# Start-up reordered: loads split over more semaphores, x loaded in quarters, and low-part and first-score work moved from the GpSimd to the Vector engine

A Trainium2 kernel in raw Bass, reviewed for correctness before it was run.

## The reference

~~~python
import numpy as np
import jax
import jax.numpy as jnp
def _softmax(x, axis=-1):
    return jax.nn.softmax(x, axis=axis)
def _gelu(x):
    return jax.nn.gelu(x, approximate=True)
def _silu(x):
    return jax.nn.silu(x)
def _sigmoid(x):
    return jax.nn.sigmoid(x)
def _layernorm(x, axis=-1, eps=1e-05):
    m = jnp.mean(x, axis=axis, keepdims=True)
    v = jnp.var(x, axis=axis, keepdims=True)
    return (x - m) / jnp.sqrt(v + eps)
def _scatter_add(tgt, idx, src, axis=0):
    return tgt.at[idx].add(src)
def _segment_sum(src, seg, n):
    return jax.ops.segment_sum(src, seg, n)
kernel_name = 'mk_adj_resnorm_d2_adj_r2_8384bf'
def setup_inputs(seed: int=0):
    np.random.seed(seed)
    _w = jnp.asarray
    def _rec_inputs():
        import jax
        import jax.numpy as jnp
        _gk = jax.random.key(seed)
        x = -0.0005207 + 1.001 * jax.random.normal(jax.random.fold_in(_gk, 1), (8, 2048, 64), jnp.float32)
        _w = (1.0 + jnp.arange(2048, dtype=jnp.float32)) ** (-0.5)
        _w = _w / _w.mean()
        _pij = jnp.clip(0.00390625 * _w[:, None] * _w[None, :], 0.0, 1.0)
        _a = jax.random.uniform(jax.random.fold_in(_gk, 2), (2048, 2048)) < _pij
        adj = _a.astype(jnp.int32)
        return (x, adj)
    x, adj = _rec_inputs()
    def _L0_gnn_setup():
        import jax, jax.numpy as jnp
        import numpy as np
        B, N, FIN, FOUT = (8, 2048, 64, 64)
        NEG_SLOPE = 0.01
        key = jax.random.key(seed)
        k1, k2, k3, k4, k5 = jax.random.split(key, 5)
        inp = jax.random.normal(k1, (B, N, FIN), dtype=jnp.float32)
        adj = jax.random.randint(k2, (N, N), 0, 2, dtype=jnp.int32)
        W_w = jax.random.normal(k3, (FOUT, FIN), dtype=jnp.float32) * (1.0 / np.sqrt(FIN))
        W_b = jax.random.normal(k4, (FOUT,), dtype=jnp.float32) * 0.01
        a = jax.random.normal(k5, (2 * FOUT, N), dtype=jnp.float32) * (1.414 / np.sqrt(2 * FOUT + N))
        return {'inp': inp, 'adj': adj, 'W_w': W_w, 'W_b': W_b, 'a': a}
    _L0_gnn_all = _L0_gnn_setup()
    _L0_gnn_in = {k: v for k, v in _L0_gnn_all.items() if k in ('W_w', 'W_b', 'a')}
    del _L0_gnn_all
    def _L1_gnn_setup():
        import jax, jax.numpy as jnp
        import numpy as np
        NEG = -1e+16
        LN_EPS = 1e-05
        def _gat_layer(h, mask, b):
            scores = jnp.einsum('...nd,...md->...nm', h, h)
            scores = jnp.where(mask, scores, NEG)
            attn = jax.nn.softmax(scores, axis=-1)
            return jnp.einsum('...nm,...md->...nd', attn, h) + b
        key = jax.random.key(seed)
        ks = jax.random.split(key, 6)
        B, N, C, H, D = (8, 1024, 64, 4, 64)
        x = jax.random.normal(ks[0], (B, N, C), dtype=jnp.float32)
        graph = jax.random.randint(ks[1], (N, N), 0, 2, dtype=jnp.int32)
        bnd_h = float(np.sqrt(6.0 / (C + D)))
        Wh = jax.random.uniform(ks[2], (H, D, C), jnp.float32, -bnd_h, bnd_h)
        bh = jnp.zeros((H, D), jnp.float32)
        bnd_o = float(np.sqrt(6.0 / (H * D + D)))
        Wo = jax.random.uniform(ks[3], (D, H * D), jnp.float32, -bnd_o, bnd_o)
        bo = jnp.zeros((D,), jnp.float32)
        gamma = jnp.ones((D,), jnp.float32)
        beta = jnp.zeros((D,), jnp.float32)
        return {'x': x, 'graph': graph, 'Wh': Wh, 'bh': bh, 'Wo': Wo, 'bo': bo, 'gamma': gamma, 'beta': beta}
    _L1_gnn_all = _L1_gnn_setup()
    _L1_gnn_in = {k: v for k, v in _L1_gnn_all.items() if k in ('Wh', 'bh', 'Wo', 'bo', 'gamma', 'beta')}
    del _L1_gnn_all
    return {'x': x, 'adj': adj, 'L0_gnn_W_w': _L0_gnn_in['W_w'], 'L0_gnn_W_b': _L0_gnn_in['W_b'], 'L0_gnn_a': _L0_gnn_in['a'], 'L1_gnn_Wh': _L1_gnn_in['Wh'], 'L1_gnn_bh': _L1_gnn_in['bh'], 'L1_gnn_Wo': _L1_gnn_in['Wo'], 'L1_gnn_bo': _L1_gnn_in['bo'], 'L1_gnn_gamma': _L1_gnn_in['gamma'], 'L1_gnn_beta': _L1_gnn_in['beta']}
def reference(x, adj, L0_gnn_W_w, L0_gnn_W_b, L0_gnn_a, L1_gnn_Wh, L1_gnn_bh, L1_gnn_Wo, L1_gnn_bo, L1_gnn_gamma, L1_gnn_beta):
    import jax
    import jax.numpy as jnp
    def _L0_gnn_ref(inp, adj, W_w, W_b, a):
        import jax, jax.numpy as jnp
        import numpy as np
        B, N, FIN, FOUT = (8, 2048, 64, 64)
        NEG_SLOPE = 0.01
        h = jnp.einsum('bnf,of->bno', inp, W_w) + W_b
        h = h.at[:, 0, :].set(0.0)
        mask = (adj[1:, :] > 0).astype(h.dtype)
        neigh = jnp.einsum('ji,bjf->bif', mask, h[:, :N - 1, :])
        s = jnp.einsum('bif,fi->bi', h, a[:FOUT]) + jnp.einsum('bif,fi->bi', neigh, a[FOUT:])
        s = s.at[:, 0].set(0.0)
        hsum = h.sum(axis=1)
        h_prime = s[:, :, None] * hsum[:, None, :]
        return jnp.where(h_prime >= 0, h_prime, NEG_SLOPE * h_prime)
    def _L1_gnn_ref(x, graph, Wh, bh, Wo, bo, gamma, beta):
        import jax, jax.numpy as jnp
        import numpy as np
        NEG = -1e+16
        LN_EPS = 1e-05
        def _gat_layer(h, mask, b):
            scores = jnp.einsum('...nd,...md->...nm', h, h)
            scores = jnp.where(mask, scores, NEG)
            attn = jax.nn.softmax(scores, axis=-1)
            return jnp.einsum('...nm,...md->...nd', attn, h) + b
        B, N, C = x.shape
        H, D, _ = Wh.shape
        mask = graph + jnp.eye(N, dtype=graph.dtype) > 0
        h = jnp.einsum('bnc,hdc->bhnd', x, Wh)
        out_h = _gat_layer(h, mask[None, None], bh[None, :, None, :])
        cat = jnp.transpose(out_h, (0, 2, 1, 3)).reshape(B, N, H * D)
        z = jax.nn.leaky_relu(cat, negative_slope=0.2)
        h2 = jnp.einsum('bnk,dk->bnd', z, Wo)
        out2 = _gat_layer(h2, mask[None], bo)
        z2 = jax.nn.leaky_relu(out2, negative_slope=0.2)
        mu = jnp.mean(z2, axis=-1, keepdims=True)
        var = jnp.mean(jnp.square(z2 - mu), axis=-1, keepdims=True)
        out = (z2 - mu) * jax.lax.rsqrt(var + LN_EPS) * gamma + beta
        return out
    x = _layernorm(x + _L0_gnn_ref(x, adj, L0_gnn_W_w, L0_gnn_W_b, L0_gnn_a), axis=-1)
    x = _layernorm(x + _L1_gnn_ref(x, adj, L1_gnn_Wh, L1_gnn_bh, L1_gnn_Wo, L1_gnn_bo, L1_gnn_gamma, L1_gnn_beta), axis=-1)
    return x
_drawn_inputs = setup_inputs
def setup_inputs(seed=0):
    import zlib
    import numpy as np
    out = dict(_drawn_inputs(seed))
    spreads = {'L1_gnn_bh': (0.0, 0.1),
     'L1_gnn_bo': (0.0, 0.1),
     'L1_gnn_gamma': (1.0, 0.2),
     'L1_gnn_beta': (0.0, 0.1)}
    factors = {}
    for name, (base, spread) in spreads.items():
        noise = np.random.default_rng([zlib.crc32(name.encode()), seed]).standard_normal(out[name].shape)
        drawn = base * np.exp(spread * noise) if base else spread * noise
        out[name] = jnp.asarray(drawn.astype(out[name].dtype))
    for name, factor in factors.items():
        out[name] = (out[name] * factor).astype(out[name].dtype)
    return out
~~~

## The kernel before

This version passed the check below.

Parts that the change does not touch are left out, as marked.

~~~python
from contextlib import ExitStack, contextmanager
import concourse.bass as bass
from concourse import mybir
ALU = mybir.AluOpType
ACT = mybir.ActivationFunctionType
AX = mybir.AxisListType
F32 = mybir.dt.float32
F16 = mybir.dt.float16
BF16 = mybir.dt.bfloat16
I32 = mybir.dt.int32
U32 = mybir.dt.uint32
P = 128
B, N, D = 8, 2048, 64
H = 4
NT = N // P
BD = B * D
BANK = 512
SCALE = 32768.0
MASKED_SCORE = 1e16
EPS = 1e-5
LAYER1 = B * H
INSTANCES = LAYER1 + B
OPERAND_DMAS = 4
G = 4
UNITS = B * NT // G
FLUSH = 8
NORM_FLUSH = 9
LOG_SCALE = 10.397207708399179
HALF = NT // 2 * D
def build(nc, x, adj, w0, b0, a, wh, bh, wo, bo, gamma, beta, out):
    ctx = ExitStack()
    with ctx:
        def sb(name, shape, dt):
            return ctx.enter_context(nc.sbuf_tensor(name, shape, dt))
        def dram(name, shape, dt):
            return nc.dram_tensor(name, shape, dt, kind="Internal").ap()
        made = {}
        def sem(name):
            if name not in made:
                made[name] = ctx.enter_context(nc.semaphore(name))
# ... lines 41 to 99 left out
        ps = ctx.enter_context(nc.psum_tensor("ps", [P, 8, BANK], F32))
        block = ctx.enter_context(nc.Block())
        def pair(ap):
            return ap.rearrange("p (b c) -> p b c", c=D)
        def unrolled(eng, step, first, count, pause=None, whole=False):
            second = first == LAYER1
            def run(i, p, fresh=False):
# ... lines 107 to 130 left out
        def strided(eng, first, end, by):
            with eng.Fori(first // by, end // by) as i:
                yield i * by
        def col(ap, i, w=1):
            return ap[:, i * w:(i + 1) * w] if isinstance(i, int) else ap[:, bass.ts(i, w)]
        def gate(eng, name):
# ... lines 137 to 176 left out
        def centred(i):
            return a_work[i % 2][:, 2, :] if i // 2 % 2 == 0 else work2[:, i % 2, :]
        def adj_tile(k):
            return (k + 1) % NT
        def adjacent(t, i):
            return mask[:, t * N + i * P:t * N + (i + 1) * P]
        def high_bank(half):
            return ps[:, 4 + half, :].bitcast(BF16)
# ... lines 185 to 198 left out
        def over_features(ap):
            return ap.rearrange("p (t o) -> p t o", o=1).to_broadcast([P, NT, D])
        def parameter(k):
            return rows[:, k:k + 1, :].to_broadcast([P, NT, D])
        def x1_of(b):
            return col(xs, b, NT * D)
        def y_of(b):
            return (hi_lo[:, 0].bitcast(F32), lo_hi[:, 0].bitcast(F32), v_parts[:, 0].bitcast(F32), operands[:, 2, 1].bitcast(F32),
                    hi_lo[:, 1].bitcast(F32), lo_hi[:, 1].bitcast(F32), outs[:, 0], outs[:, 1])[b]
        def sum_of(b):
            return ps[:, 2 * b:2 * b + 2, :].rearrange("p a n -> p (a n)") if b < 4 else x1_of(b)
        def ln_of(k, b):
            return ln[:, k, b * NT:(b + 1) * NT]
        def squares(b):
            return scores[:, 0, b % 2 * NT * D:(b % 2 + 1) * NT * D]
        def group_at(back, lag, second):
            if back(lag) and back(lag)[2] % 4 == 3:
                old, held, tt = back(lag)
                return old, held, tt // 4, (old - (LAYER1 if second else 0)) * 4 + tt // 4 + 1
            return None
        def group_bank(k):
            return ps[:, 6 + k % 2, 0:4 * D]
        def group_out(held, k):
            return outs[:, held, k * 4 * D:(k + 1) * 4 * D]
        def group_squares(k):
            return operands[:, 2, 0, k % 2 * 8 * D:(k % 2 + 1) * 8 * D].bitcast(F32)
        def over_four(ap):
            return ap.rearrange("p (t o) -> p t o", o=1).to_broadcast([P, 4, D])
        def once(eng, made, n):
            eng.wait_ge(sem(f"n_{made}"), n)
        @block.sync
        def _(sp):
            sp.dma_start(w_nat[0:D, 0:D], w0).then_inc(sem("weights_loaded"), 16)
            sp.dma_start(w_nat[:, D:3 * D].rearrange("p (k c) -> p k c", k=2),
                         wh.rearrange("(k h) d c -> (h d) k c", k=2)).then_inc(sem("weights_loaded"), 16)
            sp.dma_start(w_nat[0:D, 3 * D:7 * D], wo).then_inc(sem("weights_loaded"), 16)
            sp.dma_start(bh_rows[:, :, :].rearrange("p h d -> p (h d)"),
                         bh.rearrange("h d -> (h d)").rearrange("(o n) -> o n", o=1).to_broadcast([P, H * D])).then_inc(sem("weights_loaded"), 16)
            sp.dma_start(a_in, a).then_inc(sem("weights_loaded"), 16)
            sp.wait_ge(sem("twice_cleared"), 1)
            for k in range(2):
                sp.dma_start(w0_twice[k * D:(k + 1) * D, k * D:(k + 1) * D], w0).then_inc(sem("weights_loaded"), 16)
                sp.dma_start(w0_twice[k * D:(k + 1) * D, P + k:P + k + 1], b0.rearrange("(c o) -> c o", o=1)).then_inc(sem("weights_loaded"), 16)
            for k, row in enumerate((b0, bo, gamma, beta)):
                sp.dma_start(rows[:, k, :], row.rearrange("(o c) -> o c", o=1).to_broadcast([P, D])).then_inc(sem("weights_loaded"), 16)
            def load_x(half):
                for b in range(B):
                    w = slice(half * NT // 2 * D, (half + 1) * NT // 2 * D)
                    sp.dma_start(x1_of(b)[:, w], x[b].rearrange("(p t) c -> p (t c)", t=NT)[:, w]).then_inc(sem(f"x_loaded{half}"), 16)
            def load_adj(k):
                t = adj_tile(k)
                sp.dma_start(adj_slots[k % 3], adj.rearrange("(p t) m -> p (t m)", t=NT)[:, t * N:(t + 1) * N]).then_inc(sem(f"adj_loaded{k % 3}"), 16)
            load_x(0)
            for k in range(3):
                load_adj(k)
            load_x(1)
            for k in range(3, NT):
                sp.wait_ge(sem("mask_made"), k - 2)
                load_adj(k)
                if k == 12:
                    sp.wait_ge(sem("lo_made"), NT)
                    sp.wait_ge(sem("shift_cleared"), 1)
                    sp.wait_ge(sem("hi_made"), NT)
                    for lo, hi in ((0, 112), (112, 127)):
                        sp.dma_start(shifted[lo + 1:hi + 1, 0:BD], h_hi[lo:hi, (NT - 1) * BD:NT * BD]).then_inc(sem("shifted_in"), 16)
                        sp.dma_start(shifted[lo + 1:hi + 1, BD:2 * BD], h_lo[lo:hi, (NT - 1) * BD:NT * BD]).then_inc(sem("shifted_in"), 16)
            def store_h(b, w):
                sp.wait_ge(sem("p1_lo"), b * 4 + w + 1)
                sp.dma_start(h_d[:, b * H:(b + 1) * H, w * G * P:(w + 1) * G * P] if isinstance(b, int) else
                             h_d[:, bass.ts(b, H), w * G * P:(w + 1) * G * P],
                             h_parts(w).rearrange("p (h n) -> p h n", h=H)).then_inc(sem(f"h_stored{w}"), 16)
            def store_hT(b, w):
                sp.wait_ge(sem("p1_hT_a"), b * 4 + w + 1)
                sp.wait_ge(sem("p1_hT_b"), b * 4 + w + 1)
                sp.dma_start((hT_d[b * H * P:(b + 1) * H * P, w * G * P:(w + 1) * G * P] if isinstance(b, int) else
# ... lines 274 to 281 left out
            def load_part(i, parity, k):
                s = sem(f"operands{parity}")
                if k == 3:
                    sp.dma_start(v_parts[:, parity, :], h_d[:, i, :] if isinstance(i, int) else h_d[:, bass.ds(i, 1), :]).then_inc(s, 16)
                    return
                to, row, at, rows_ = ((hi_lo, 0, 0, P), (lo_hi, 0, D, D), (lo_hi, D, 0, D))[k]
                at = i * P + at
                sp.dma_start(to[row:row + rows_, parity, :],
                             hT_d[at:at + rows_, :] if isinstance(i, int) else hT_d[bass.ds(at, rows_), :]).then_inc(s, 16)
            for w in range(4):
# ... lines 292 to 390 left out
            for b in (0, 1, 2, 3, 4, 5, 7, 6):
                once(sp, f"done{b}", 1)
                sp.dma_start(out[b].rearrange("(p t) c -> p (t c)", t=NT), x1_of(b)).then_inc(sem("out_stored"), 16)
            sp.wait_ge(sem("out_stored"), 16 * B)
        @block.gpsimd
        def _(pool):
            pool.memset(w0_twice, 0.0).then_inc(sem("twice_cleared"), 1)
            pool.memset(ident[:, :], 0.0).then_inc(sem("pool_const"), 1)
            pool.memset(node_on[:, :], 1.0).then_inc(sem("pool_const"), 1)
            pool.memset(half_neg[:, :], -0.5).then_inc(sem("pool_const"), 1)
            pool.memset(w0T2[:, :], 0.0).then_inc(sem("w0T2_cleared"), 1)
            pool.memset(shifted[0:1, :], 0.0).then_inc(sem("shift_cleared"), 1)
            pool.wait_ge(sem("pool_const"), 3)
            pool.affine_select(out=ident[:, :], in_=ident[:, :], compare_op=ALU.not_equal, fill=1.0,
                               base=0, pattern=[[-1, P]], channel_multiplier=1).then_inc(sem("pool_const"), 1)
            pool.memset(node_on[0:1, 0:1], 0.0).then_inc(sem("pool_const"), 1)
            pool.wait_ge(sem("pool_const"), 5)
            pool.tensor_copy(ident16[:, :], ident[:, :]).then_inc(sem("pool_const"), 1)
            pool.tensor_copy(ident_h[:, :], ident[:, :]).then_inc(sem("pool_const"), 1)
            pool.tensor_scalar(off_diagonal[:, :], ident[:, :], -1.0, 1.0, ALU.mult, ALU.add).then_inc(sem("off_made"), 1)
            pool.tensor_copy(node_h[:, :], node_on[:, 0:2]).then_inc(sem("node_made"), 1)
            for k in range(NT):
                pool.wait_ge(sem(f"x_loaded{k // 8}"), 16 * B)
                pool.wait_ge(sem("hi_made"), k + 1)
                remainder = pool.tensor_tensor(pair(col(h_lo, k, BD)), x_btc[:, :, k, :], pair(col(h_hi, k, BD)), ALU.subtract)
                if k == 0:
                    remainder.then_inc(sem("first_lo"), 1)
                    pool.wait_ge(sem("first_lo"), 1)
                    pool.memset(h_lo[0:1, 0:BD], 0.0).then_inc(sem("lo_made"), 1)
                else:
                    remainder.then_inc(sem("lo_made"), 1)
            pool.wait_ge(sem("a_copied"), 4)
            for k in range(NT):
                since(pool, sem("s1_made"), k - 1)
                pool.tensor_tensor(pair(work[:, k % 2, :]), x_btc[:, :, k, :], aT[:, k:k + 1, 0:D].to_broadcast([P, B, D]),
                                   ALU.mult).then_inc(sem("s1_prod"), 1)
            for i in range(NT):
                w = slice(i % 2 * B, (i % 2 + 1) * B)
                pool.wait_ge(sem("a_var"), i + 1)
                since(pool, sem("x1_done"), i - 1)
                pool.tensor_tensor(small[:, 3, w], small[:, 2, w], half_neg[:, 0:B], ALU.pow).then_inc(sem("a_rstd"), 1)
            pool.wait_ge(sem("x1_done"), NT)
            def part_step(k, u):
                since(pool, sem("p1_xT"), k - 1)
                gate(pool, "pool")
                x1 = col(xs, k, G * D).rearrange("p (s c) -> p s c", s=G)
                pool.tensor_copy(x_parts(u)[:, :, 0, :], x1).then_inc(sem("x1_hi"), 1)
                pool.wait_ge(sem("x1_hi"), k + 1)
                gate(pool, "pool")
                pool.tensor_tensor(x_parts(u)[:, :, 1, :], x1, x_parts(u)[:, :, 0, :], ALU.subtract).then_inc(sem("x1_lo"), 1)
            pool.tensor_copy(bias.rearrange("p (b h) d -> p b (h d)", h=H),
                             bh_rows[:, :, :].rearrange("p (o h) d -> p o (h d)", o=1).to_broadcast([P, B, H * D])).then_inc(sem("bias_made"), 1)
            def mask_step(t):
                m = col(mask, t, N)
                pool.tensor_scalar(m, m, -1.0, MASKED_SCORE, ALU.add, ALU.mult).then_inc(sem("mask_scaled"), 1)
                pool.wait_ge(sem("mask_scaled"), t + 1)
                gate(pool, "pool")
                d = mask[:, t * (N + P):t * (N + P) + P]
                pool.tensor_tensor(d, d, off_diagonal[:, :], ALU.mult).then_inc(sem("mask_ready"), 1)
            for t in range(NT):
                part_step(2 * t, 0)
                part_step(2 * t + 1, 1)
                mask_step(t)
            def tile_step(g, i, t, p, back, second):
                u = 1 - t % 2
                if back(1):
                    pool.wait_ge(sem("exp_done"), g)
                    gate(pool, "pool")
                    for half in range(2):
                        if back(3):
                            pool.wait_ge(sem(f"low_turned{half}{u}"), turns(g - 3, u))
                            gate(pool, "pool")
                        w = slice(half * N // 2, (half + 1) * N // 2)
                        pool.tensor_tensor(low[:, u, w], probs[:, u, w], high[:, u, w], ALU.subtract).then_inc(sem(f"low{half}"), 1)
            unrolled(pool, tile_step, 0, LAYER1)
            with pool.Fori(0, B) as b:
                pool.tensor_tensor(by_tile(x1_of(b)), by_tile(x1_of(b)), parameter(3), ALU.add).then_inc(sem("beta_added"), 1)
            unrolled(pool, tile_step, LAYER1, B)
            def scale_y(b):
                if b < 6:
                    pool.wait_ge(sem(f"y_loaded{b}"), 16)
                once(pool, "root", 1 if b < 7 else 2)
                pool.tensor_tensor(by_tile(y_of(b)), by_tile(y_of(b)), over_features(ln_of(2, b)), ALU.mult).then_inc(sem("n_scaled"), 1)
            for b in range(B):
                scale_y(b)
        @block.tensor
        def _(pe):
            pe.wait_ge(sem("pool_const"), 7)
            for _ in range(123):
                pe.transpose(banks16(7, 1)[:, 0:P], ident_h[:, :], ident_h[:, :])
            pe.wait_ge(sem("weights_loaded"), 16 * 13)
            pe.transpose(ps[0:D, 0, 0:D], w_nat[0:D, 0:D], ident[0:D, 0:D])
            for k in range(2):
                pe.transpose(ps[0:D, 0, D + k * P:D + (k + 1) * P], w_nat[:, D + k * D:D + (k + 1) * D], ident[:, :])
            for k in range(H):
                last = pe.transpose(ps[0:D, 1, k * D:(k + 1) * D], w_nat[0:D, 3 * D + k * D:3 * D + (k + 1) * D], ident[0:D, 0:D])
            last.then_inc(sem("weights_turned"), 1)
            for t in range(NT):
                a_t = a_in.rearrange("f (p t) -> f t p", t=NT)[:, t, :]
                pe.matmul(ps[:, 2 + t // 4, t % 4 * P:(t % 4 + 1) * P], a_t, w0_twice[:, 0:P], start=True, stop=True)
                turned = pe.matmul(ps[:, 6, 2 * t:2 * t + 2], a_t, w0_twice[:, P:P + 2], start=True, stop=True)
            turned.then_inc(sem("a_turned"), 1)
            pe.wait_ge(sem("weights_copied"), 2)
            pe.wait_ge(sem("w16_lo"), 4)
            pe.wait_ge(sem("a_copied"), 4)
            pe.wait_ge(sem("c_copied"), 1)
            pe.wait_ge(sem("degree_cleared"), 1)
            pe.wait_ge(sem("node_made"), 1)
            def neighbours(bank, t, i, hi, lo, start, stop):
                pe.matmul(ps[:, bank, :], adjacent(t, i), hi, start=start, stop=False)
                return pe.matmul(ps[:, bank, :], adjacent(t, i), lo, start=False, stop=stop)
            def degree(t):
                for i in range(NT):
                    pe.matmul(ps[:, 7, i:i + 1], adjacent(t, i), node_h[:, 0:1] if t < 2 else node_h[:, 1:2],
                              start=(t == adj_tile(0) and i == 0), stop=False)
            def sum_x(k):
                for g in range(4):
                    for part in (h_hi, h_lo):
                        last = pe.matmul(ps[:, 7, NT + g:NT + g + 1], part[:, k * BD + g * P:k * BD + (g + 1) * P], node_h[:, 1:2],
                                         start=False, stop=(k == NT - 1 and g == 3 and part is h_lo))
                return last
            for k in range(NT - 1):
                pe.wait_ge(sem("mask_made"), k + 1)
                pe.wait_ge(sem("hi_made"), k + 1)
                pe.wait_ge(sem("lo_made"), k + 1)
                for i in range(7):
                    neighbours(i, adj_tile(k), i, col(h_hi, k, BD), col(h_lo, k, BD), k == 0, False)
                degree(adj_tile(k))
                sum_x(k)
            pe.wait_ge(sem("mask_made"), NT)
            pe.wait_ge(sem("hi_made"), NT)
            pe.wait_ge(sem("lo_made"), NT)
            degree(0)
            sum_x(NT - 1).then_inc(sem("degree_ready"), 1)
            pe.wait_ge(sem("shifted_in"), 16 * 4)
            for i in range(4):
                last = neighbours(i, 0, i, shifted[:, 0:BD], shifted[:, BD:2 * BD], False, True)
            last.then_inc(sem("neigh_ready"), 1)
            pe.wait_ge(sem("share_product"), 1)
            pe.wait_ge(sem("x_sums_made"), 1)
            for g in range(4):
                last = pe.matmul(ps[:, 7, g * P:(g + 1) * P], x_sums[:, g, :], w0T2[:, :], start=True, stop=True)
            last.then_inc(sem("hsum_ready"), 1)
            for i in range(4, 7):
                last = neighbours(i, 0, i, shifted[:, 0:BD], shifted[:, BD:2 * BD], False, True)
            last.then_inc(sem("neigh_ready"), 1)
            for i in range(7, NT):
# ... lines 538 to 541 left out
                for k in range(NT - 1):
                    neighbours(i % 8, adj_tile(k), i, col(h_hi, k, BD), col(h_lo, k, BD), k == 0, False)
                neighbours(i % 8, 0, i, shifted[:, 0:BD], shifted[:, BD:2 * BD], False, True).then_inc(sem("neigh_ready"), 1)
            def turn_x1(k, u):
                since(pe, sem("x1_lo"), k + 1)
# ... lines 547 to 577 left out
            def tile_step(g, i, t, p, back, second):
# ... lines 579 to 591 left out
                for half in range(2):
# ... lines 593 to 599 left out
                    if turning:
# ... lines 601 to 603 left out
                        for j in range(8):
                            key = (8 * half + j) * P
                            flipped = pe.transpose(high_bank(half)[:, j * P:(j + 1) * P], high[:, u, key:key + P], ident16[:, :])
                        flipped.then_inc(sem(f"turned{half}"), 1)
                if back(3):
                    old, held, tt = back(3)
# ... lines 610 to 617 left out
                    added.then_inc(sem("high_weighed"), 1)
            unrolled(pe, tile_step, 0, LAYER1, whole=True)
            def turn_z(k, w):
                u = w % 2
# ... lines 622 to 639 left out
                pe.wait_ge(sem("p2_zT_b"), k + 1)
                since(pe, sem("p2_lo"), k - 1)
                for s in range(G):
                    for h in range(H):
                        for part in range(2):
                            last = pe.matmul(ps[:, 4 + u, s * D:(s + 1) * D], zT_parts(u)[:, (h * G + s) * P:(h * G + s + 1) * P],
                                             w16[:, 1, part, h * D:(h + 1) * D],
                                             start=(h == 0 and part == 0), stop=(h == H - 1 and part == 1))
                last.then_inc(sem("p2_h"), 1)
                if within(k - 1):
                    turn_h2(k - 1, (w + 3) % 4)
            turn_z(0, 0)
            quads(pe, p2_step)
            turn_h2(UNITS - 1, 3)
            unrolled(pe, tile_step, LAYER1, B, whole=True)
        @block.scalar
        def _(act):
            act.wait_ge(sem("pool_const"), 7)
            def high_x(half):
                act.wait_ge(sem(f"x_loaded{half}"), 16 * B)
                for k in range(half * 8, half * 8 + 8):
                    act.activation(pair(col(h_hi, k, BD)), x_btc[:, :, k, :], ACT.Copy, scale=node_on[:, k:k + 1]).then_inc(sem("hi_made"), 1)
            act.wait_ge(sem("a_turned"), 1)
            for q in range(4):
                act.copy(aT[:, 4 * q:4 * q + 4, :], ps[:, 2 + q, :].rearrange("p (j n) -> p j n", j=4)).then_inc(sem("a_copied"), 1)
            act.copy(c12[:, :, :], ps[:, 6, 0:2 * NT].rearrange("p (t k) -> p t k", k=2)).then_inc(sem("c_copied"), 1)
            high_x(0)
            high_x(1)
            def normalize(i):
                sm = small[:, :, i % 2 * B:(i % 2 + 1) * B]
                act.wait_ge(sem("a_rstd"), i + 1)
                for b in range(B):
                    scaled = act.activation(x_btc[:, b, i, :], pair(centred(i))[:, b, :], ACT.Copy, scale=sm[:, 3, b:b + 1])
                scaled.then_inc(sem("x1_done"), 1)
            for i in range(NT):
                if i % 2 == 0 and i:
                    normalize(i - 2)
                    normalize(i - 1)
                act.wait_ge(sem("a_centred"), i + 1)
                since(act, sem("a_ssq"), i - 1)
                act.square(a_work[i % 2][:, 3, :], centred(i)).then_inc(sem("a_squared"), 1)
            normalize(NT - 2)
            normalize(NT - 1)
            def copy_xT(k, u):
                act.wait_ge(sem("p1_xT"), k + 1)
                since(act, sem("p1_h"), k - 1)
# ... lines 686 to 763 left out
            def scale_x(b):
                once(act, "root2", b // 4 + 1)
                for t in range(NT):
                    w = slice(t * D, (t + 1) * D)
                    scaled = act.activation(x1_of(b)[:, w], sum_of(b)[:, w], ACT.Copy, scale=ln_of(5, b)[:, t:t + 1])
                scaled.then_inc(sem(f"n_done{b}"), 1)
            for b in range(5):
                square_x(b)
            scale_x(0)
            square_x(5)
            scale_x(1)
            square_x(6)
            scale_x(2)
            square_x(7)
            scale_x(3)
            scale_x(6)
        @block.vector
        def _(dve):
            dve.wait_ge(sem("weights_loaded"), 16 * 13)
            dve.wait_ge(sem("weights_turned"), 1)
            dve.memset(ps[:, 7, 0:NT + 4], 0.0).then_inc(sem("degree_cleared"), 1)
            dve.wait_ge(sem("w0T2_cleared"), 1)
            for k in range(2):
                dve.tensor_copy(w0T2[k * D:(k + 1) * D, k * D:(k + 1) * D], ps[0:D, 0, 0:D]).then_inc(sem("weights_copied"), 1)
            for k, wT in enumerate((ps[0:D, 0, D:D + H * D], ps[0:D, 1, 0:H * D])):
                for half in range(2):
                    w = slice(half * D, (half + 1) * D)
                    dve.tensor_copy(w16[w, k, 0, :], wT).then_inc(sem("w16_hi"), 1)
                dve.wait_ge(sem("w16_hi"), 2 * k + 2)
                for half in range(2):
                    w = slice(half * D, (half + 1) * D)
                    dve.tensor_tensor(w16[w, k, 1, :], wT, w16[0:D, k, 0, :], ALU.subtract).then_inc(sem("w16_lo"), 1)
            b0_all = rows[:, 0:1, :].to_broadcast([P, B, D])
            for k in range(NT):
                dve.wait_ge(sem(f"adj_loaded{k % 3}"), k // 3 * 16 + 16)
                dve.tensor_scalar(col(mask, adj_tile(k), N).rearrange("p (t q) -> p t q", t=NT),
                                  adj_slots[k % 3].rearrange("p (q t) -> p t q", t=NT), 0.0, None, ALU.is_gt).then_inc(sem("mask_made"), 1)
                if k >= 8:
                    for j in (2 * k - 16, 2 * k - 15):
                        dve.wait_ge(sem("s1_prod"), j + 1)
                        dve.tensor_reduce(s1[:, j, :], pair(work[:, j % 2, :]), AX.X, ALU.add).then_inc(sem("s1_made"), 1)
            dve.wait_ge(sem("degree_ready"), 1)
            dve.wait_ge(sem("c_copied"), 1)
            dve.tensor_copy(x_sums, ps[:, 7, NT:NT + 4].rearrange("p (g o) -> p g o", o=1).to_broadcast([P, 4, P])).then_inc(sem("x_sums_made"), 1)
            dve.tensor_tensor(shares[:, :], ps[:, 7, 0:NT], c12[:, :, 1], ALU.mult).then_inc(sem("share_product"), 1)
            dve.wait_ge(sem("share_product"), 1)
            dve.tensor_tensor(shares[:, :], shares[:, :], c12[:, :, 0], ALU.add).then_inc(sem("shares_made"), 1)
            dve.wait_ge(sem("shares_made"), 1)
            dve.wait_ge(sem("s1_made"), NT)
            dve.tensor_tensor(s1[:, :, :], s1[:, :, :], shares[:, :].rearrange("p (t o) -> p t o", o=1).to_broadcast([P, NT, B]),
                              ALU.add).then_inc(sem("s1_made"), 1)
            def over(ap):
                return ap.rearrange("p (b o) -> p b o", o=1).to_broadcast([P, B, D])
            def spread(i):
                v, sm = i % 2, small[:, :, i % 2 * B:(i % 2 + 1) * B]
                dve.wait_ge(sem("a_squared"), i + 1)
                dve.tensor_reduce(sm[:, 2, :], pair(a_work[v][:, 3, :]), AX.X, ALU.add).then_inc(sem("a_ssq"), 1)
            def variance(i):
                sm = small[:, :, i % 2 * B:(i % 2 + 1) * B]
                dve.wait_ge(sem("a_ssq"), i + 1)
                dve.tensor_scalar(sm[:, 2, :], sm[:, 2, :], 1.0 / D, EPS, ALU.mult, ALU.add).then_inc(sem("a_var"), 1)
            for i0 in range(0, NT, 2):
                dve.wait_ge(sem("neigh_ready"), 1 if i0 < 3 else max(2, i0 - 3))
                both = [(i, a_work[i % 2], small[:, :, i % 2 * B:(i % 2 + 1) * B]) for i in (i0, i0 + 1)]
                for i, w, sm in both:
                    dve.tensor_tensor(pair(w[:, 0, :]), pair(ps[:, i % 8, :]), aT[:, i:i + 1, D:P].to_broadcast([P, B, D]),
                                      ALU.mult).then_inc(sem("neigh_free"), 1)
                if i0 == 0:
                    dve.wait_ge(sem("hsum_ready"), 1)
                    dve.scalar_tensor_tensor(pair(hsum[:, :]), b0_all, float(N - 1), pair(ps[:, 7, :]),
                                             ALU.mult, ALU.add).then_inc(sem("hsum_copied"), 1)
                    dve.wait_ge(sem("s1_made"), NT + 1)
                    dve.wait_ge(sem("hsum_copied"), 1)
                for i, w, sm in both:
                    dve.wait_ge(sem("neigh_free"), i + 1)
                    dve.tensor_reduce(sm[:, 0, :], pair(w[:, 0, :]), AX.X, ALU.add).then_inc(sem("s2_made"), 1)
                for i, w, sm in both:
                    dve.wait_ge(sem("s2_made"), i + 1)
                    dve.tensor_tensor(sm[:, 1, :], sm[:, 0, :], s1[:, i, :], ALU.add).then_inc(sem("s_sum"), 1)
                for i, w, sm in both:
                    dve.wait_ge(sem("s_sum"), i + 1)
                    dve.tensor_scalar(sm[:, 1, :], sm[:, 1, :], node_on[:, i:i + 1], None, ALU.mult).then_inc(sem("s_made"), 1)
                for i, w, sm in both:
                    dve.wait_ge(sem("s_made"), i + 1)
                    dve.tensor_tensor(pair(w[:, 0, :]), pair(hsum[:, :]), over(sm[:, 1, :]), ALU.mult).then_inc(sem("hp"), 1)
                if i0:
                    for i in (i0 - 2, i0 - 1):
# ... lines 851 to 853 left out
                for i, w, sm in both:
                    dve.wait_ge(sem("hp"), i + 1)
                    dve.scalar_tensor_tensor(w[:, 1, :], w[:, 0, :], 0.01, w[:, 0, :], ALU.mult, ALU.max).then_inc(sem("hp_leaky"), 1)
                for i, w, sm in both:
                    dve.wait_ge(sem("hp_leaky"), i + 1)
                    dve.tensor_tensor(pair(w[:, 1, :]), pair(w[:, 1, :]), x_btc[:, :, i, :], ALU.add).then_inc(sem("a_y"), 1)
                for i, w, sm in both:
                    dve.wait_ge(sem("a_y"), i + 1)
                    dve.tensor_reduce(sm[:, 0, :], pair(w[:, 1, :]), AX.X, ALU.add).then_inc(sem("a_mean"), 1)
                for i, w, sm in both:
                    dve.wait_ge(sem("a_mean"), i + 1)
                    since(dve, sem("x1_done"), i - 3)
                    dve.scalar_tensor_tensor(pair(centred(i)), over(sm[:, 0, :]), -1.0 / D, pair(w[:, 1, :]),
                                             ALU.mult, ALU.add).then_inc(sem("a_centred"), 1)
            for i in (NT - 2, NT - 1):
                spread(i)
# ... lines 870 to 875 left out
            def p1_step(k, w, b):
                u = w % 2
                dve.wait_ge(sem("p1_hi"), k + 1)
                dve.tensor_tensor(by_tiles(h_parts(w), 1), products(u), by_tiles(h_parts(w), 0), ALU.subtract).then_inc(sem("p1_lo"), 1)
                if within(k - 1):
                    copy_hT(k - 1, (w + 3) % 4)
            quads(dve, p1_step)
            copy_hT(UNITS - 1, 3)
            def tile_step(g, i, t, p, back, second):
# ... lines 885 to 898 left out
                if t < NT:
                    dve.wait_ge(sem("masked1"), g + 1)
                    dve.tensor_scalar(shifted_max[:, u:u + 1], neg_max[:, u:u + 1], LOG_SCALE, None, ALU.add).then_inc(sem("max_shifted"), 1)
                if back(2):
                    if isinstance(i, int) and i == 0 and t <= 3:
# ... lines 904 to 932 left out
            def split_z(back, second):
# ... lines 934 to 937 left out
                if group_at(back, 7, second):
                    old, held, k, n = group_at(back, 7, second)
                    dve.wait_ge(sem("out_high"), n)
                    dve.tensor_tensor(z_halves(held, k, 1), by_tile(group_bank(k)), z_halves(held, k, 0), ALU.subtract).then_inc(sem("out_copied"), 1)
            def normalize(back, second):
                if group_at(back, 5, second):
# ... lines 944 to 946 left out
                if group_at(back, 6, second):
                    old, held, k, n = group_at(back, 6, second)
                    total = ln[:, 0, k % 2 * 4:k % 2 * 4 + 4]
                    dve.wait_ge(sem("n_leaky"), n)
                    dve.tensor_reduce(total, by_tile(group_bank(k)), AX.X, ALU.add).then_inc(sem("n_sum"), 1)
                    dve.wait_ge(sem("n_sum"), n)
                    dve.scalar_tensor_tensor(by_tile(group_bank(k)), over_four(total), -1.0 / D, by_tile(group_bank(k)), ALU.mult, ALU.add).then_inc(sem("n_centred"), 1)
                if group_at(back, 7, second):
                    old, held, k, n = group_at(back, 7, second)
                    dve.wait_ge(sem("n_squared"), n)
                    dve.tensor_tensor(by_tile(group_out(held, k)), by_tile(group_bank(k)),
                                      rows[:, 2:3, :].to_broadcast([P, 4, D]), ALU.mult).then_inc(sem("out_copied"), 1)
                if group_at(back, 9, second):
                    old, held, k, n = group_at(back, 9, second)
# ... lines 961 to 963 left out
                    dve.tensor_reduce(ln[:, 1, first:first + 4] if isinstance(old, int) else ln[:, 1, bass.ds(first, 4)],
                                      by_tile(group_squares(k)), AX.X, ALU.add).then_inc(sem("n_ssq"), 1)
            dve.wait_ge(sem("mask_ready"), NT)
            dve.wait_ge(sem("bias_made"), 1)
# ... lines 968 to 977 left out
            def p2_step(k, w, b):
# ... lines 979 to 982 left out
                dve.tensor_tensor(h2_part(w, 1), ps[:, 4 + u, 0:G * D].rearrange("p (s d) -> p s d", s=G), h2_part(w, 0),
                                  ALU.subtract).then_inc(sem("p2_lo"), 1)
                if within(k - 1):
                    copy_h2T(k - 1, (w + 3) % 4)
# ... lines 987 to 989 left out
            def centre_x(b):
                x2 = sum_of(b)
                once(dve, "scaled", b + 1)
                dve.wait_ge(sem("beta_added"), B)
                dve.tensor_tensor(x2, y_of(b), x1_of(b), ALU.add).then_inc(sem("n_added"), 1)
                once(dve, "added", b + 1)
                dve.tensor_reduce(ln_of(3, b), by_tile(x2), AX.X, ALU.add).then_inc(sem("n_sum2"), 1)
                once(dve, "sum2", b + 1)
                dve.scalar_tensor_tensor(by_tile(x2), over_features(ln_of(3, b)), -1.0 / D, by_tile(x2), ALU.mult, ALU.add).then_inc(sem("n_centred2"), 1)
            def spread_x(b):
                once(dve, "squared2", b + 1)
                dve.tensor_reduce(ln_of(4, b), by_tile(squares(b)), AX.X, ALU.add).then_inc(sem("n_ssq2"), 1)
            newton_steps = []
            def roots(k, first, end, total, n, name):
# ... lines 1004 to 1021 left out
            def scale_x(b):
                once(dve, "root2", 2)
                dve.tensor_tensor(by_tile(x1_of(b)), by_tile(x1_of(b)), over_features(ln_of(5, b)), ALU.mult).then_inc(sem(f"n_done{b}"), 1)
            unrolled(dve, tile_step, LAYER1, B, pause=lambda: roots(1, 0, B - 1, "ssq", 4 * (B - 1), "root"))
            centre_x(0)
# ... lines 1027 to 1038 left out
_INS = ['x', 'adj', 'L0_gnn_W_w', 'L0_gnn_W_b', 'L0_gnn_a', 'L1_gnn_Wh', 'L1_gnn_bh', 'L1_gnn_Wo', 'L1_gnn_bo',
        'L1_gnn_gamma', 'L1_gnn_beta']
def kernel(**inputs):
# ... lines 1042 to 1047 left out
    for name in _INS:
        v = _np.ascontiguousarray(inputs[name])
        arrays[f"in_{name}"] = v
        args.append(nc.dram_tensor(f"in_{name}", v.shape, _mybir.dt.from_np(v.dtype), kind="ExternalInput").ap())
    args.append(nc.dram_tensor("out_0", (B, N, D), F32, kind="ExternalOutput").ap())
# ... lines 1053 to 1056 left out
~~~

## The change

The change shortens the kernel's start. Small weights needed early get their own semaphores, x arrives in four strided DMAs that interleave with the adjacency tiles, and the `a` projection runs before the other weight transposes. The `h_lo` remainders and the `s1` products move from GpSimd to the Vector engine. There they interleave with mask making, and a fused multiply by `node_on` replaces the separate clearing of node 0.

~~~diff
--- before.py
+++ after.py
@@ -227,32 +227,35 @@
         def once(eng, made, n):
             eng.wait_ge(sem(f"n_{made}"), n)
         @block.sync
         def _(sp):
-            sp.dma_start(w_nat[0:D, 0:D], w0).then_inc(sem("weights_loaded"), 16)
-            sp.dma_start(w_nat[:, D:3 * D].rearrange("p (k c) -> p k c", k=2),
-                         wh.rearrange("(k h) d c -> (h d) k c", k=2)).then_inc(sem("weights_loaded"), 16)
-            sp.dma_start(w_nat[0:D, 3 * D:7 * D], wo).then_inc(sem("weights_loaded"), 16)
-            sp.dma_start(bh_rows[:, :, :].rearrange("p h d -> p (h d)"),
-                         bh.rearrange("h d -> (h d)").rearrange("(o n) -> o n", o=1).to_broadcast([P, H * D])).then_inc(sem("weights_loaded"), 16)
-            sp.dma_start(a_in, a).then_inc(sem("weights_loaded"), 16)
+            sp.dma_start(w_nat[0:D, 0:D], w0).then_inc(sem("w0_loaded"), 16)
             sp.wait_ge(sem("twice_cleared"), 1)
             for k in range(2):
-                sp.dma_start(w0_twice[k * D:(k + 1) * D, k * D:(k + 1) * D], w0).then_inc(sem("weights_loaded"), 16)
-                sp.dma_start(w0_twice[k * D:(k + 1) * D, P + k:P + k + 1], b0.rearrange("(c o) -> c o", o=1)).then_inc(sem("weights_loaded"), 16)
-            for k, row in enumerate((b0, bo, gamma, beta)):
-                sp.dma_start(rows[:, k, :], row.rearrange("(o c) -> o c", o=1).to_broadcast([P, D])).then_inc(sem("weights_loaded"), 16)
-            def load_x(half):
-                for b in range(B):
-                    w = slice(half * NT // 2 * D, (half + 1) * NT // 2 * D)
-                    sp.dma_start(x1_of(b)[:, w], x[b].rearrange("(p t) c -> p (t c)", t=NT)[:, w]).then_inc(sem(f"x_loaded{half}"), 16)
+                sp.dma_start(w0_twice[k * D:(k + 1) * D, k * D:(k + 1) * D], w0).then_inc(sem("w0_loaded"), 16)
+                sp.dma_start(w0_twice[k * D:(k + 1) * D, P + k:P + k + 1], b0.rearrange("(c o) -> c o", o=1)).then_inc(sem("w0_loaded"), 16)
+            sp.dma_start(a_in, a).then_inc(sem("a_loaded"), 16)
+            def load_x(q):
+                w = slice(q * G * D, (q + 1) * G * D)
+                sp.dma_start(xs[:, :].rearrange("p (b n) -> p b n", b=B)[:, :, w],
+                             x.rearrange("b (p t) c -> p b (t c)", t=NT)[:, :, w]).then_inc(sem(f"x_loaded{q}"), 16)
             def load_adj(k):
                 t = adj_tile(k)
                 sp.dma_start(adj_slots[k % 3], adj.rearrange("(p t) m -> p (t m)", t=NT)[:, t * N:(t + 1) * N]).then_inc(sem(f"adj_loaded{k % 3}"), 16)
             load_x(0)
-            for k in range(3):
-                load_adj(k)
+            load_adj(0)
+            sp.dma_start(w_nat[:, D:3 * D].rearrange("p (k c) -> p k c", k=2),
+                         wh.rearrange("(k h) d c -> (h d) k c", k=2)).then_inc(sem("weights_loaded"), 16)
+            sp.dma_start(w_nat[0:D, 3 * D:7 * D], wo).then_inc(sem("weights_loaded"), 16)
             load_x(1)
+            load_adj(1)
+            sp.dma_start(bh_rows[:, :, :].rearrange("p h d -> p (h d)"),
+                         bh.rearrange("h d -> (h d)").rearrange("(o n) -> o n", o=1).to_broadcast([P, H * D])).then_inc(sem("weights_loaded"), 16)
+            for k, row in enumerate((b0, bo, gamma, beta)):
+                sp.dma_start(rows[:, k, :], row.rearrange("(o c) -> o c", o=1).to_broadcast([P, D])).then_inc(sem("weights_loaded"), 16)
+            load_x(2)
+            load_adj(2)
+            load_x(3)
             for k in range(3, NT):
                 sp.wait_ge(sem("mask_made"), k - 2)
                 load_adj(k)
                 if k == 12:
@@ -408,23 +411,8 @@
             pool.tensor_copy(ident16[:, :], ident[:, :]).then_inc(sem("pool_const"), 1)
             pool.tensor_copy(ident_h[:, :], ident[:, :]).then_inc(sem("pool_const"), 1)
             pool.tensor_scalar(off_diagonal[:, :], ident[:, :], -1.0, 1.0, ALU.mult, ALU.add).then_inc(sem("off_made"), 1)
             pool.tensor_copy(node_h[:, :], node_on[:, 0:2]).then_inc(sem("node_made"), 1)
-            for k in range(NT):
-                pool.wait_ge(sem(f"x_loaded{k // 8}"), 16 * B)
-                pool.wait_ge(sem("hi_made"), k + 1)
-                remainder = pool.tensor_tensor(pair(col(h_lo, k, BD)), x_btc[:, :, k, :], pair(col(h_hi, k, BD)), ALU.subtract)
-                if k == 0:
-                    remainder.then_inc(sem("first_lo"), 1)
-                    pool.wait_ge(sem("first_lo"), 1)
-                    pool.memset(h_lo[0:1, 0:BD], 0.0).then_inc(sem("lo_made"), 1)
-                else:
-                    remainder.then_inc(sem("lo_made"), 1)
-            pool.wait_ge(sem("a_copied"), 4)
-            for k in range(NT):
-                since(pool, sem("s1_made"), k - 1)
-                pool.tensor_tensor(pair(work[:, k % 2, :]), x_btc[:, :, k, :], aT[:, k:k + 1, 0:D].to_broadcast([P, B, D]),
-                                   ALU.mult).then_inc(sem("s1_prod"), 1)
             for i in range(NT):
                 w = slice(i % 2 * B, (i % 2 + 1) * B)
                 pool.wait_ge(sem("a_var"), i + 1)
                 since(pool, sem("x1_done"), i - 1)
@@ -477,20 +465,22 @@
         def _(pe):
             pe.wait_ge(sem("pool_const"), 7)
             for _ in range(123):
                 pe.transpose(banks16(7, 1)[:, 0:P], ident_h[:, :], ident_h[:, :])
-            pe.wait_ge(sem("weights_loaded"), 16 * 13)
+            pe.wait_ge(sem("w0_loaded"), 16 * 5)
             pe.transpose(ps[0:D, 0, 0:D], w_nat[0:D, 0:D], ident[0:D, 0:D])
+            pe.wait_ge(sem("a_loaded"), 16)
+            for t in range(NT):
+                a_t = a_in.rearrange("f (p t) -> f t p", t=NT)[:, t, :]
+                pe.matmul(ps[:, 2 + t // 4, t % 4 * P:(t % 4 + 1) * P], a_t, w0_twice[:, 0:P], start=True, stop=True)
+                turned = pe.matmul(ps[:, 6, 2 * t:2 * t + 2], a_t, w0_twice[:, P:P + 2], start=True, stop=True)
+            turned.then_inc(sem("a_turned"), 1)
+            pe.wait_ge(sem("weights_loaded"), 16 * 2)
             for k in range(2):
                 pe.transpose(ps[0:D, 0, D + k * P:D + (k + 1) * P], w_nat[:, D + k * D:D + (k + 1) * D], ident[:, :])
             for k in range(H):
                 last = pe.transpose(ps[0:D, 1, k * D:(k + 1) * D], w_nat[0:D, 3 * D + k * D:3 * D + (k + 1) * D], ident[0:D, 0:D])
             last.then_inc(sem("weights_turned"), 1)
-            for t in range(NT):
-                a_t = a_in.rearrange("f (p t) -> f t p", t=NT)[:, t, :]
-                pe.matmul(ps[:, 2 + t // 4, t % 4 * P:(t % 4 + 1) * P], a_t, w0_twice[:, 0:P], start=True, stop=True)
-                turned = pe.matmul(ps[:, 6, 2 * t:2 * t + 2], a_t, w0_twice[:, P:P + 2], start=True, stop=True)
-            turned.then_inc(sem("a_turned"), 1)
             pe.wait_ge(sem("weights_copied"), 2)
             pe.wait_ge(sem("w16_lo"), 4)
             pe.wait_ge(sem("a_copied"), 4)
             pe.wait_ge(sem("c_copied"), 1)
@@ -654,18 +644,19 @@
             unrolled(pe, tile_step, LAYER1, B, whole=True)
         @block.scalar
         def _(act):
             act.wait_ge(sem("pool_const"), 7)
-            def high_x(half):
-                act.wait_ge(sem(f"x_loaded{half}"), 16 * B)
-                for k in range(half * 8, half * 8 + 8):
+            def high_x(q):
+                act.wait_ge(sem(f"x_loaded{q}"), 16)
+                for k in range(4 * q, 4 * q + 4):
                     act.activation(pair(col(h_hi, k, BD)), x_btc[:, :, k, :], ACT.Copy, scale=node_on[:, k:k + 1]).then_inc(sem("hi_made"), 1)
+            high_x(0)
             act.wait_ge(sem("a_turned"), 1)
             for q in range(4):
                 act.copy(aT[:, 4 * q:4 * q + 4, :], ps[:, 2 + q, :].rearrange("p (j n) -> p j n", j=4)).then_inc(sem("a_copied"), 1)
             act.copy(c12[:, :, :], ps[:, 6, 0:2 * NT].rearrange("p (t k) -> p t k", k=2)).then_inc(sem("c_copied"), 1)
-            high_x(0)
-            high_x(1)
+            for q in range(1, 4):
+                high_x(q)
             def normalize(i):
                 sm = small[:, :, i % 2 * B:(i % 2 + 1) * B]
                 act.wait_ge(sem("a_rstd"), i + 1)
                 for b in range(B):
@@ -778,9 +769,20 @@
             scale_x(3)
             scale_x(6)
         @block.vector
         def _(dve):
-            dve.wait_ge(sem("weights_loaded"), 16 * 13)
+            def low_x(k):
+                dve.wait_ge(sem(f"x_loaded{k // 4}"), 16)
+                dve.wait_ge(sem("hi_made"), k + 1)
+                dve.scalar_tensor_tensor(pair(col(h_lo, k, BD)), x_btc[:, :, k, :], node_on[:, k:k + 1], pair(col(h_hi, k, BD)),
+                                         ALU.mult, ALU.subtract).then_inc(sem("lo_made"), 1)
+            def make_mask(k):
+                dve.wait_ge(sem(f"adj_loaded{k % 3}"), k // 3 * 16 + 16)
+                dve.tensor_scalar(col(mask, adj_tile(k), N).rearrange("p (t q) -> p t q", t=NT),
+                                  adj_slots[k % 3].rearrange("p (q t) -> p t q", t=NT), 0.0, None, ALU.is_gt).then_inc(sem("mask_made"), 1)
+            dve.wait_ge(sem("pool_const"), 7)
+            low_x(0)
+            make_mask(0)
             dve.wait_ge(sem("weights_turned"), 1)
             dve.memset(ps[:, 7, 0:NT + 4], 0.0).then_inc(sem("degree_cleared"), 1)
             dve.wait_ge(sem("w0T2_cleared"), 1)
             for k in range(2):
@@ -793,16 +795,18 @@
                 for half in range(2):
                     w = slice(half * D, (half + 1) * D)
                     dve.tensor_tensor(w16[w, k, 1, :], wT, w16[0:D, k, 0, :], ALU.subtract).then_inc(sem("w16_lo"), 1)
             b0_all = rows[:, 0:1, :].to_broadcast([P, B, D])
+            dve.wait_ge(sem("a_copied"), 4)
             for k in range(NT):
-                dve.wait_ge(sem(f"adj_loaded{k % 3}"), k // 3 * 16 + 16)
-                dve.tensor_scalar(col(mask, adj_tile(k), N).rearrange("p (t q) -> p t q", t=NT),
-                                  adj_slots[k % 3].rearrange("p (q t) -> p t q", t=NT), 0.0, None, ALU.is_gt).then_inc(sem("mask_made"), 1)
-                if k >= 8:
-                    for j in (2 * k - 16, 2 * k - 15):
-                        dve.wait_ge(sem("s1_prod"), j + 1)
-                        dve.tensor_reduce(s1[:, j, :], pair(work[:, j % 2, :]), AX.X, ALU.add).then_inc(sem("s1_made"), 1)
+                if k:
+                    low_x(k)
+                    make_mask(k)
+                v = work[:, k % 2, :]
+                dve.tensor_tensor(pair(v), x_btc[:, :, k, :], aT[:, k:k + 1, 0:D].to_broadcast([P, B, D]), ALU.mult).then_inc(sem("s1_prod"), 1)
+                dve.wait_ge(sem("s1_prod"), k + 1)
+                dve.tensor_reduce(s1[:, k, :], pair(v), AX.X, ALU.add).then_inc(sem("s1_made"), 1)
+            dve.wait_ge(sem("weights_loaded"), 16 * 7)
             dve.wait_ge(sem("degree_ready"), 1)
             dve.wait_ge(sem("c_copied"), 1)
             dve.tensor_copy(x_sums, ps[:, 7, NT:NT + 4].rearrange("p (g o) -> p g o", o=1).to_broadcast([P, 4, P])).then_inc(sem("x_sums_made"), 1)
             dve.tensor_tensor(shares[:, :], ps[:, 7, 0:NT], c12[:, :, 1], ALU.mult).then_inc(sem("share_product"), 1)
~~~

## The check

The check is the build for the chip, then a run in the instruction-level simulator with its race detector on. The run must end, and the outputs must be finite and agree with the reference within bounds. The ways it can end:

A. it passes
B. a data race: two accesses to the same memory (SBUF, PSUM or DRAM) that nothing orders, a PSUM bank conflict among them
C. a semaphore race: a wait that different increments can meet, or an increment or clear that is not ordered with a wait and can change what the wait sees
D. deadlock or hang: instructions wait on each other for ever, whether the build finds the cycle, the simulator stops, or the run times out
E. NaN or inf turns up in an output or on the way
F. wrong values: finite, but they differ from the reference by more than the check allows
G. a read of memory that was never written or still holds another tile's data, or an access out of bounds
H. the build refuses the kernel: no space, an operand or instruction that the hardware rules do not allow, or a check of the builder such as low-precision accumulation
I. the chip stops the program with an error

## The review, before the run

**Least trusted: `weights_loaded`.** Seven SP DMAs now increment it: `wh`, `wo`, `bh_rows` and four `rows`, 112 in all. TensorE waits for a part of that with `pe.wait_ge(sem("weights_loaded"), 16 * 2)` and then transposes `w_nat[:, D:3 * D]` and the `wo` columns.

SP waits on nothing between issuing `wo` and the last `rows` load; its next wait is `mask_made` at k = 3. So all seven DMAs can be in flight together. The Trainium skill's DMA page says completion is not FIFO per issuing engine and that DMAs sharing a semaphore can fill each other's counts. `wh` plus one `rows` load also makes 32, with `wo` still missing.

The old code waited for all 13 DMAs. The other DMA waits in view take a full count (`w0_loaded` 80, `a_loaded` 16, `x_loaded{q}` 16) or keep one DMA in flight per semaphore (`adj_loaded{k % 3}`). This wait is the exception, and a race detector can report it in the first microseconds.

**Second fault: a cycle between SP and VectorE.**
- SP at `if k == 12` runs `sp.wait_ge(sem("lo_made"), NT)`, which needs 16, before it issues `load_adj(13)`.
- `lo_made` used to come from GpSimd, independent of the masks. It now comes from `low_x(k)`, which VectorE runs in order with `make_mask(k)`.
- After `low_x(13)` the count is 14. `make_mask(13)` waits for `adj_loaded1 >= 4*16+16 = 80`, meaning loads 1, 4, 7, 10 and 13.
- Load 13 has not been issued, so `low_x(14)` and `low_x(15)` never run. SP waits for 16 and VectorE for load 13, for ever.

Nothing shown breaks this cycle. If the run survives the semaphore check, it hangs here. The hang comes only after thirteen adjacency tiles have been loaded, well after the `weights_loaded` wait.

**Checked and found safe**
- `w0_loaded`: 1 + 2·2 DMAs give 80, and TensorE waits for `16 * 5`. `twice_cleared` still precedes the writes into `w0_twice`.
- x quarters: `w` covers 256 columns, which is tiles 4q to 4q+3 of every batch. `high_x(q)` and `low_x(k)` with `k // 4` agree with that, and the two DMA sides both have shape [128, 8, 256].
- `adj_loaded{k % 3}`: reloading a slot waits for `mask_made >= k - 2`, so each semaphore has one load in flight.
- Node 0: `node_on[0, 0]` is 0 and VectorE waits for `pool_const >= 7`. Then x·0 − h_hi is 0 there, as the removed memset gave. Elsewhere the factor is 1.
- `work[:, k % 2]`: the product is awaited by `s1_prod >= k + 1` before its reduce. Two trips later the slot is rewritten after an in-order reduce and a later awaited product.
- `s1_made` reaches 16 in the loop and 17 after adding the shares, matching both waits.
- `hi_made`: ACT produces the first four before `a_turned`, so `low_x(0)` does not depend on the `a` path. No cycle forms there.
- PSUM: the `a` matmuls use banks 2 to 6 and the weight transposes banks 0 and 1. The memset of bank 7 follows `weights_turned`, which comes after the warm-up transposes. The neighbour matmuls still wait for `a_copied`, `c_copied`, `weights_copied` and `w16_lo`.
- `rows` and `bh_rows`: VectorE waits for `16 * 7` before `b0_all` is read. GpSimd's copy of `bh_rows` is ordered behind that through `x1_done`.
- Numerics: the same products and remainders are computed, on another engine.

The doubt is which fault is reported first. If the detector took SP's queue as FIFO, or reported only at the end, the hang would come first. The hardware rule and the earlier position of the ambiguous wait favour the semaphore report.

Chances: A 1%, B 2%, C 50%, D 44%, E 0%, F 1%, G 1%, H 1%, I 0%.

Forecast: C.

## The result

The version failed with a semaphore race.

~~~text
SemaphoreRace: PE (I-4742) waits for semaphore $105 weights_loaded >= 32, which can be met by SP (I-61) (incremented it to 16), SP (I-62) (incremented it to 32) and also by SP (I-68) (incremented it to 96), SP (I-69) (incremented it to 112): on hardware the wait may pass after either.
~~~

## The repair

A later version passed the same check. Against the failing version:

~~~diff
--- before.py
+++ after.py
@@ -243,21 +243,21 @@
                 sp.dma_start(adj_slots[k % 3], adj.rearrange("(p t) m -> p (t m)", t=NT)[:, t * N:(t + 1) * N]).then_inc(sem(f"adj_loaded{k % 3}"), 16)
             load_x(0)
             load_adj(0)
             sp.dma_start(w_nat[:, D:3 * D].rearrange("p (k c) -> p k c", k=2),
                          wh.rearrange("(k h) d c -> (h d) k c", k=2)).then_inc(sem("weights_loaded"), 16)
             sp.dma_start(w_nat[0:D, 3 * D:7 * D], wo).then_inc(sem("weights_loaded"), 16)
             load_x(1)
             load_adj(1)
             sp.dma_start(bh_rows[:, :, :].rearrange("p h d -> p (h d)"),
-                         bh.rearrange("h d -> (h d)").rearrange("(o n) -> o n", o=1).to_broadcast([P, H * D])).then_inc(sem("weights_loaded"), 16)
+                         bh.rearrange("h d -> (h d)").rearrange("(o n) -> o n", o=1).to_broadcast([P, H * D])).then_inc(sem("rows_loaded"), 16)
             for k, row in enumerate((b0, bo, gamma, beta)):
-                sp.dma_start(rows[:, k, :], row.rearrange("(o c) -> o c", o=1).to_broadcast([P, D])).then_inc(sem("weights_loaded"), 16)
+                sp.dma_start(rows[:, k, :], row.rearrange("(o c) -> o c", o=1).to_broadcast([P, D])).then_inc(sem("rows_loaded"), 16)
             load_x(2)
             load_adj(2)
             load_x(3)
             for k in range(3, NT):
                 sp.wait_ge(sem("mask_made"), k - 2)
                 load_adj(k)
                 if k == 12:
                     sp.wait_ge(sem("lo_made"), NT)
                     sp.wait_ge(sem("shift_cleared"), 1)
@@ -793,25 +793,27 @@
                     dve.tensor_copy(w16[w, k, 0, :], wT).then_inc(sem("w16_hi"), 1)
                 dve.wait_ge(sem("w16_hi"), 2 * k + 2)
                 for half in range(2):
                     w = slice(half * D, (half + 1) * D)
                     dve.tensor_tensor(w16[w, k, 1, :], wT, w16[0:D, k, 0, :], ALU.subtract).then_inc(sem("w16_lo"), 1)
             b0_all = rows[:, 0:1, :].to_broadcast([P, B, D])
             dve.wait_ge(sem("a_copied"), 4)
             for k in range(NT):
                 if k:
-                    low_x(k)
+                    for j in (2 * k - 1, 2 * k):
+                        if j < NT:
+                            low_x(j)
                     make_mask(k)
                 v = work[:, k % 2, :]
                 dve.tensor_tensor(pair(v), x_btc[:, :, k, :], aT[:, k:k + 1, 0:D].to_broadcast([P, B, D]), ALU.mult).then_inc(sem("s1_prod"), 1)
                 dve.wait_ge(sem("s1_prod"), k + 1)
                 dve.tensor_reduce(s1[:, k, :], pair(v), AX.X, ALU.add).then_inc(sem("s1_made"), 1)
-            dve.wait_ge(sem("weights_loaded"), 16 * 7)
+            dve.wait_ge(sem("rows_loaded"), 16 * 5)
             dve.wait_ge(sem("degree_ready"), 1)
             dve.wait_ge(sem("c_copied"), 1)
             dve.tensor_copy(x_sums, ps[:, 7, NT:NT + 4].rearrange("p (g o) -> p g o", o=1).to_broadcast([P, 4, P])).then_inc(sem("x_sums_made"), 1)
             dve.tensor_tensor(shares[:, :], ps[:, 7, 0:NT], c12[:, :, 1], ALU.mult).then_inc(sem("share_product"), 1)
             dve.wait_ge(sem("share_product"), 1)
             dve.tensor_tensor(shares[:, :], shares[:, :], c12[:, :, 0], ALU.add).then_inc(sem("shares_made"), 1)
             dve.wait_ge(sem("shares_made"), 1)
             dve.wait_ge(sem("s1_made"), NT)
             dve.tensor_tensor(s1[:, :, :], s1[:, :, :], shares[:, :].rearrange("p (t o) -> p t o", o=1).to_broadcast([P, NT, B]),
~~~

## Which parts matter

Each of these was run through the same check:

- only the part of the repair at lines 252 to 254 (from `bh.rearrange("h d -> (h d)").rearrange("(o n) -> o n", o=1).to_broadca`) of the failing version: deadlocked ("DeadlockException: Deadlock detected! / simulate(): machine quiescent with 22 timeline(s) still parked — deadlock: /   core 0 I-17705: parked on SemWait { wait: SyncWait { sync_type: semaphore, id: 219, ant_name: Some("a_centred"), wait_mode: sem_ge_imm, wait_value: Some(1), wait_reg: None }, receive_overhead_ns: 8 }")
- only the part of the repair at lines 802 to 802 (from `low_x(k)`) of the failing version: failed with a semaphore race, as before
- only the part of the repair at lines 808 to 808 (from `dve.wait_ge(sem("weights_loaded"), 16 * 7)`) of the failing version: failed with a semaphore race, as before
- the repair without its part at lines 252 to 254 (from `bh.rearrange("h d -> (h d)").rearrange("(o n) -> o n", o=1).to_broadca`) of the failing version: failed with a semaphore race, as before
- the repair without its part at lines 802 to 802 (from `low_x(k)`) of the failing version: deadlocked ("DeadlockException: Deadlock detected! / simulate(): machine quiescent with 22 timeline(s) still parked — deadlock: /   core 0 I-17705: parked on SemWait { wait: SyncWait { sync_type: semaphore, id: 219, ant_name: Some("a_centred"), wait_mode: sem_ge_imm, wait_value: Some(1), wait_reg: None }, receive_overhead_ns: 8 }")
- the repair without its part at lines 808 to 808 (from `dve.wait_ge(sem("weights_loaded"), 16 * 7)`) of the failing version: deadlocked ("DeadlockException: Deadlock detected! / simulate(): machine quiescent with 19 timeline(s) still parked — deadlock: /   core 0 I-17705: parked on SemWait { wait: SyncWait { sync_type: semaphore, id: 219, ant_name: Some("a_centred"), wait_mode: sem_ge_imm, wait_value: Some(1), wait_reg: None }, receive_overhead_ns: 8 }")

## Why

**The fault.** The failing version puts seven DMAs on one semaphore: `wh`, `wo`, `bh_rows`, then `rows` for `b0`, `bo`, `gamma` and `beta`. Each adds 16, so the total is 112. TensorE waits for part of that total, `pe.wait_ge(sem("weights_loaded"), 16 * 2)`, and then transposes the columns of `w_nat` that `wh` and `wo` fill.

SP waits on nothing between issuing `wo` and issuing the last `rows` load, so all seven may be in flight at once. Reaching 32 then does not show that `wh` and `wo` have landed.

**Reading the message.** In issue order the counts are 16 (`wh`), 32 (`wo`), 48 (`bh_rows`), 64, 80, 96 and 112. So I-61 and I-62 are `wh` and `wo`. I-68, to 96, and I-69, to 112, are the sixth and seventh increments: trips k = 2 and 3 of the `rows` loop, `gamma` and `beta`. The checker says the wait may pass on either pair. The old code waited for `16 * 13`, the full count, so no part was ambiguous.

**What removes it.** Lines 252 to 254 move `bh_rows` and the four `rows` loads to `rows_loaded`. Then `weights_loaded` totals 32 and `16 * 2` is its full count. This is a cure: the wait now proves that both loads TensorE reads have landed. The repair without these lines fails with the same race.

Line 808 is the companion of that rename. With only two increments left, `16 * 7` on `weights_loaded` can never be met; the repair without line 808 deadlocks. Its new wait, `16 * 5` on `rows_loaded`, is again a full count.

**The second fault, hidden behind the first.** Line 802 has nothing to do with the semaphore race: alone, it leaves the race as before. The repair without it deadlocks. In code order:
- SP, trip k = 12: `load_adj(12)`, then `sp.wait_ge(sem("lo_made"), NT)` for 16. `load_adj(13)` comes one trip later.
- VectorE, trip 13: `low_x(13)` brings `lo_made` to 14. Then `make_mask(13)` waits for `adj_loaded1` at 13 // 3 * 16 + 16 = 80, which needs loads 1, 4, 7, 10 and 13. `low_x(14)` comes one trip later.

SP waits for increments that lie behind VectorE's wait, and VectorE waits for a load that lies behind SP's. Line 802 runs `low_x(2k - 1)` and `low_x(2k)` in trip k. So `low_x(15)` runs in trip 8, before `make_mask(8)`, and `lo_made` reaches 16 using no adjacency load past the eighth. That is a cure as well.

Lines 252 to 254 alone end in deadlock with 22 parked timelines, the same number as the repair without line 802. The version with lines 252 to 254 alone holds two blockages, the cycle in the loop and the unreachable `16 * 7` after it. The loop comes first on VectorE.

**What stays open.** The deadlock messages print only one parked wait, for `a_centred` at 1. The one such wait printed is ACT's at i = 0, and VectorE raises `a_centred` only after both blockages, so it is a consequence. That SP and VectorE hold each other is read from the code. The race message lists two later increments, and the evidence does not say why the other three are not named.

## On a chip

Yes, it could: the Trainium skill's page "DMA: Bandwidth & Descriptors" says completion is not FIFO per issuing engine and that DMAs in flight on one semaphore can fill each other's counts, so TensorE could transpose parts of `w_nat` that have not landed. Whether the timing of this kernel would ever expose it was not run. The cycle between SP and VectorE would also hang a chip, which rests on the code.

## The review in hindsight

The review was right, and it found both faults. The deciding step was to count the increments on `weights_loaded` (seven, 112) against the wait for 32, and to note that "SP waits on nothing between issuing `wo` and the last `rows` load". That made the partial wait ambiguous.

Its second finding, SP at k = 12 against `make_mask(13)`, is borne out by the run of the repair without line 802, which deadlocks.

Its order of the two also held: the TensorE wait comes before the loop in which the cycle closes, and the race is what the run reported. The near-even chances for C and D came from doubt about how the detector treats SP's queue and when it reports. The skill's DMA page, which the review itself cited, already answers the first of these for the hardware.

## What to carry to other kernels

When loads are reordered or a full wait is cut to a smaller count, add up the increments of every DMA that may have been issued on that semaphore by the time the wait passes. Where those loads may be in flight at once, a wait for less than that sum does not say which of them have landed, so give each group that is waited for separately its own semaphore, and change every wait that used the old total. When work moves to another engine, trace the waits on its semaphore again: a count that used to advance independently may now stand behind a load that its own waiter has yet to issue. One reported race can hide a deadlock further on.
